# First version of a hand-synchronised two-layer graph network kernel (masked 16-head attention, then edge-softmax aggregation) with streamed fp32 weights and on-chip edge matrices

A Trainium2 kernel in raw Bass, reviewed for correctness before it was run.

## The reference

~~~python
import numpy as np
import jax
import jax.numpy as jnp
def _softmax(x, axis=-1):
    return jax.nn.softmax(x, axis=axis)
def _gelu(x):
    return jax.nn.gelu(x, approximate=True)
def _silu(x):
    return jax.nn.silu(x)
def _sigmoid(x):
    return jax.nn.sigmoid(x)
def _layernorm(x, axis=-1, eps=1e-05):
    m = jnp.mean(x, axis=axis, keepdims=True)
    v = jnp.var(x, axis=axis, keepdims=True)
    return (x - m) / jnp.sqrt(v + eps)
def _scatter_add(tgt, idx, src, axis=0):
    return tgt.at[idx].add(src)
def _segment_sum(src, seg, n):
    return jax.ops.segment_sum(src, seg, n)
kernel_name = 'mk_gnn_resnorm_d2_gnn_r32_5c9825'
def setup_inputs(seed: int=0):
    np.random.seed(seed)
    _w = jnp.asarray
    def _rec_inputs():
        import jax
        import jax.numpy as jnp
        _gk = jax.random.key(seed)
        x = -0.0005963 + 1.001 * jax.random.normal(jax.random.fold_in(_gk, 1), (96, 1024), jnp.float32)
        _s = jax.random.randint(jax.random.fold_in(_gk, 2), (1536,), 0, 96, jnp.int32)
        _d = jax.random.randint(jax.random.fold_in(_gk, 3), (1536,), 0, 96, jnp.int32)
        _loop = jnp.arange(96, dtype=jnp.int32)
        src = jnp.concatenate([_s, _d, _loop])
        dst = jnp.concatenate([_d, _s, _loop])
        _o = jnp.argsort(dst, stable=True)
        src = src[_o]
        dst = dst[_o]
        edge_type_5 = jax.random.randint(jax.random.fold_in(_gk, 13), (3168,), 0, 5, jnp.int32)
        return (x, src, dst, edge_type_5)
    x, src, dst, edge_type_5 = _rec_inputs()
    def _L0_gnn_setup():
        import jax, jax.numpy as jnp
        import numpy as np
        N = 96
        E = 3072
        IN_F = 1024
        OUT_F = 1024
        H = 16
        D = OUT_F // H
        NUM_ETYPES = 4
        def _build_mask(edge_index, edge_type, edge_type_weights, dtype):
            src, dst = (edge_index[0], edge_index[1])
            w = jax.nn.softplus(edge_type_weights)
            mask = jnp.full((N, N), -jnp.inf, dtype=dtype)
            mask = mask.at[src, dst].set(w[edge_type - 1])
            diag = jnp.diagonal(mask)
            idx = jnp.arange(N)
            mask = mask.at[idx, idx].set(jnp.where(jnp.isneginf(diag), w[3], diag))
            return mask
        key = jax.random.key(seed)
        ks = jax.random.split(key, 20)
        p = lambda k, shape: jax.random.normal(k, shape, dtype=jnp.float32) * 0.02
        return {'x': jax.random.normal(ks[0], (N, IN_F), dtype=jnp.float32), 'edge_index': jax.random.randint(ks[1], (2, E), 0, N), 'edge_type': jax.random.randint(ks[2], (E,), 1, NUM_ETYPES + 1), 'edge_type_weights': jnp.ones((NUM_ETYPES,), jnp.float32) + 0.1 * jax.random.normal(ks[3], (NUM_ETYPES,), dtype=jnp.float32), 'wq': p(ks[4], (OUT_F, IN_F)), 'bq': p(ks[5], (OUT_F,)), 'wk': p(ks[6], (OUT_F, IN_F)), 'bk': p(ks[7], (OUT_F,)), 'wv': p(ks[8], (OUT_F, IN_F)), 'bv': p(ks[9], (OUT_F,)), 'wiq': p(ks[10], (OUT_F, OUT_F)), 'biq': p(ks[11], (OUT_F,)), 'wik': p(ks[12], (OUT_F, OUT_F)), 'bik': p(ks[13], (OUT_F,)), 'wiv': p(ks[14], (OUT_F, OUT_F)), 'biv': p(ks[15], (OUT_F,)), 'wo': p(ks[16], (OUT_F, OUT_F)), 'bo': p(ks[17], (OUT_F,))}
    _L0_gnn_all = _L0_gnn_setup()
    _L0_gnn_in = {k: v for k, v in _L0_gnn_all.items() if k in ('edge_type_weights', 'wq', 'bq', 'wk', 'bk', 'wv', 'bv', 'wiq', 'biq', 'wik', 'bik', 'wiv', 'biv', 'wo', 'bo')}
    del _L0_gnn_all
    def _L1_gnn_setup():
        import jax, jax.numpy as jnp
        import numpy as np
        NEG_SLOPE = 0.1
        EPS = 1e-05
        key = jax.random.key(seed)
        k1, k2, k3, k4, k5 = jax.random.split(key, 5)
        N, E, DIN, DOUT = (10000, 5000, 1024, 1024)
        x = jax.random.normal(k1, (N, DIN), dtype=jnp.float32)
        W = jax.random.normal(k2, (DIN, DOUT), dtype=jnp.float32) * 0.02
        a = jax.random.normal(k3, (1, 2 * DOUT), dtype=jnp.float32) * 0.02
        src = jax.random.randint(k4, (E,), 0, N, dtype=jnp.int64)
        dst = jax.random.randint(k5, (E,), 0, N, dtype=jnp.int64)
        return {'x': x, 'W': W, 'a': a, 'src': src, 'dst': dst}
    _L1_gnn_all = _L1_gnn_setup()
    _L1_gnn_in = {k: v for k, v in _L1_gnn_all.items() if k in ('W', 'a')}
    del _L1_gnn_all
    return {'x': x, 'src': src, 'dst': dst, 'edge_type_5': edge_type_5, 'L0_gnn_edge_type_weights': _L0_gnn_in['edge_type_weights'], 'L0_gnn_wq': _L0_gnn_in['wq'], 'L0_gnn_bq': _L0_gnn_in['bq'], 'L0_gnn_wk': _L0_gnn_in['wk'], 'L0_gnn_bk': _L0_gnn_in['bk'], 'L0_gnn_wv': _L0_gnn_in['wv'], 'L0_gnn_bv': _L0_gnn_in['bv'], 'L0_gnn_wiq': _L0_gnn_in['wiq'], 'L0_gnn_biq': _L0_gnn_in['biq'], 'L0_gnn_wik': _L0_gnn_in['wik'], 'L0_gnn_bik': _L0_gnn_in['bik'], 'L0_gnn_wiv': _L0_gnn_in['wiv'], 'L0_gnn_biv': _L0_gnn_in['biv'], 'L0_gnn_wo': _L0_gnn_in['wo'], 'L0_gnn_bo': _L0_gnn_in['bo'], 'L1_gnn_W': _L1_gnn_in['W'], 'L1_gnn_a': _L1_gnn_in['a']}
def reference(x, src, dst, edge_type_5, L0_gnn_edge_type_weights, L0_gnn_wq, L0_gnn_bq, L0_gnn_wk, L0_gnn_bk, L0_gnn_wv, L0_gnn_bv, L0_gnn_wiq, L0_gnn_biq, L0_gnn_wik, L0_gnn_bik, L0_gnn_wiv, L0_gnn_biv, L0_gnn_wo, L0_gnn_bo, L1_gnn_W, L1_gnn_a):
    import jax
    import jax.numpy as jnp
    def _L0_gnn_ref(x, edge_index, edge_type, edge_type_weights, wq, bq, wk, bk, wv, bv, wiq, biq, wik, bik, wiv, biv, wo, bo):
        import jax, jax.numpy as jnp
        import numpy as np
        N = 96
        E = 3072
        IN_F = 1024
        OUT_F = 1024
        H = 16
        D = OUT_F // H
        NUM_ETYPES = 4
        def _build_mask(edge_index, edge_type, edge_type_weights, dtype):
            src, dst = (edge_index[0], edge_index[1])
            w = jax.nn.softplus(edge_type_weights)
            mask = jnp.full((N, N), -jnp.inf, dtype=dtype)
            mask = mask.at[src, dst].set(w[edge_type - 1])
            diag = jnp.diagonal(mask)
            idx = jnp.arange(N)
            mask = mask.at[idx, idx].set(jnp.where(jnp.isneginf(diag), w[3], diag))
            return mask
        q = x @ wq.T + bq
        k = x @ wk.T + bk
        v = x @ wv.T + bv
        q2 = (q @ wiq.T + biq).reshape(N, H, D).transpose(1, 0, 2)
        k2 = (k @ wik.T + bik).reshape(N, H, D).transpose(1, 0, 2)
        v2 = (v @ wiv.T + biv).reshape(N, H, D).transpose(1, 0, 2)
        mask = _build_mask(edge_index, edge_type, edge_type_weights, x.dtype)
        scale = 1.0 / np.sqrt(D).astype(np.float32)
        scores = jnp.einsum('hnd,hmd->hnm', q2, k2) * scale + mask[None]
        attn = jax.nn.softmax(scores, axis=-1)
        out = jnp.einsum('hnm,hmd->hnd', attn, v2)
        out = out.transpose(1, 0, 2).reshape(N, OUT_F)
        return out @ wo.T + bo
    def _L1_gnn_ref(x, W, a, src, dst):
        import jax, jax.numpy as jnp
        import numpy as np
        NEG_SLOPE = 0.1
        EPS = 1e-05
        N = x.shape[0]
        d = W.shape[1]
        h = x @ W
        a_l, a_r = (a[0, :d], a[0, d:])
        al = h @ a_l
        ar = h @ a_r
        e = jnp.exp(-jax.nn.leaky_relu(al[src] + ar[dst], negative_slope=NEG_SLOPE))
        rowsum = jax.ops.segment_sum(e, src, num_segments=N)
        h_prime = jax.ops.segment_sum(e[:, None] * h[dst], src, num_segments=N)
        h_prime = h_prime / (rowsum[:, None] + EPS)
        return jax.nn.elu(h_prime)
    edge_index = jnp.stack([src, dst])
    x = _layernorm(x + _L0_gnn_ref(x, edge_index, edge_type_5, L0_gnn_edge_type_weights, L0_gnn_wq, L0_gnn_bq, L0_gnn_wk, L0_gnn_bk, L0_gnn_wv, L0_gnn_bv, L0_gnn_wiq, L0_gnn_biq, L0_gnn_wik, L0_gnn_bik, L0_gnn_wiv, L0_gnn_biv, L0_gnn_wo, L0_gnn_bo), axis=-1)
    x = _layernorm(x + _L1_gnn_ref(x, L1_gnn_W, L1_gnn_a, src, dst), axis=-1)
    return x
_drawn_inputs = setup_inputs
def setup_inputs(seed=0):
    import zlib
    import numpy as np
    out = dict(_drawn_inputs(seed))
    spreads = {}
    factors = {'L0_gnn_edge_type_weights': 42.054,
     'L0_gnn_wq': 6.761,
     'L0_gnn_bq': 8.0,
     'L0_gnn_wk': 6.74,
     'L0_gnn_bk': 64.0,
     'L0_gnn_bv': 6.031,
     'L0_gnn_wiq': 6.834,
     'L0_gnn_biq': 21.342,
     'L0_gnn_wik': 6.785,
     'L0_gnn_bik': 64.0,
     'L0_gnn_biv': 3.845}
    for name, (base, spread) in spreads.items():
        noise = np.random.default_rng([zlib.crc32(name.encode()), seed]).standard_normal(out[name].shape)
        drawn = base * np.exp(spread * noise) if base else spread * noise
        out[name] = jnp.asarray(drawn.astype(out[name].dtype))
    for name, factor in factors.items():
        out[name] = (out[name] * factor).astype(out[name].dtype)
    return out
~~~

## The kernel

A first version; none has passed the check yet.

The kernel runs both residual layers with all activations on chip and streams seven 1024x1024 weight matrices through six raw and six transposed slots. The vector engine transposes weights in 32x32 blocks, and a banded feature order makes the result usable as a matmul operand. Edge lists become one-hot matrices. These give the last-writer attention mask, by chunk-numbered values and a max, and the edge multiplicities for the second layer, so no gather or scatter is needed. Five engine programs are ordered only by explicit semaphores.

~~~python
import concourse.bass as bass
from concourse import mybir
from contextlib import ExitStack
def build(nc, x, src, dst, edge_type_5, etw, wq, bq, wk, bk, wv, bv, wiq, biq, wik, bik, wiv, biv, wo, bo,
          gat_w, gat_a, out):
    f32, bf16, i32 = mybir.dt.float32, mybir.dt.bfloat16, mybir.dt.int32
    ALU, ACT, AX = mybir.AluOpType, mybir.ActivationFunctionType, mybir.AxisListType
    N, F = x.shape
    P = 128
    KC = F // P
    HEADS, HD = 16, F // 16
    HALF = F // 2
    SCALE = HD ** -0.5
    EC = 32
    EP = src.shape[0] // EC
    EG = 4
    NEG = -1.0e30
    EPS = 1e-5
    TR = 256
    TPM = F // TR
    NRAW, NWT = 6, 6
    STREAM = [wq, wk, wiq, wik, wv, wiv, wo]
    TILES = TPM * len(STREAM)
    T_WQ, T_WK, T_WIQ, T_WIK, T_WV, T_WIV, T_WO = [TPM * m for m in range(7)]
    BANDED_OUT = (T_WQ, T_WK, T_WV)
    COLUMNS = (T_WQ, T_WK, T_WIQ, T_WIK, T_WV)
    def matrix_of(tile):
        return tile - tile % TPM
    ctx = ExitStack()
    with ctx:
        def sb(name, shape, dt=f32):
            return ctx.enter_context(nc.sbuf_tensor(name, shape, dt))
        def ps(name):
            return ctx.enter_context(nc.psum_tensor(name, [P, 512], f32))
        def sem(name):
            return ctx.enter_context(nc.semaphore(name))
        raw = sb("raw", [P, NRAW, KC * TR])
        wt = sb("wt", [P, NWT, KC * TR])
        gat_w_sb = sb("gat_w_sb", [P, KC, F])
        x_nodes = sb("x_nodes", [N, F])
        xT = sb("xT", [P, KC, N])
        qT = sb("qT", [P, KC, N])
        kT = sb("kT", [P, KC, N])
        vT = sb("vT", [P, KC, N])
        q2T = sb("q2T", [P, KC, N])
        k2T = sb("k2T", [P, KC, N])
        v2 = sb("v2", [N, F])
        probs = sb("probs", [N, HEADS, N])
        probsT = sb("probsT", [N, HEADS, N])
        mixed = sb("mixed", [N, F])
        y1 = sb("y1", [N, F])
        x1 = sb("x1", [N, F])
        bo_all = sb("bo_all", [N, F])
        gat_a_all = sb("gat_a_all", [N, 2, F])
        ident = sb("ident", [P, P])
        NB = 6
        bias_rows = sb("bias_rows", [NB * KC, P])
        biasT = sb("biasT", [P, NB * KC])
        small = sb("small", [P, 256])
        edge_rows_i = sb("edge_rows_i", [EC, 3, EP], i32)
        edge_rows = sb("edge_rows", [EC, 3, EP])
        edge_rows_b = sb("edge_rows_b", [EC, 2, EP], bf16)
        edge_cols = sb("edge_cols", [EP, 3, EC])
        edge_work = sb("edge_work", [EP, 5, EC])
        times_n = sb("times_n", [EC, EP], bf16)
        times_1 = sb("times_1", [EC, EP], bf16)
        later = sb("later", [EP, EP])
        junk = sb("junk", [P, 512])
        node_ids = sb("node_ids", [EP, N])
        chunk_base = sb("chunk_base", [EP, EC])
        diag3 = sb("diag3", [N, N])
        latest_g = sb("latest_g", [N, EC // EG, N])
        latest = sb("latest", [N, N])
        latest_i = sb("latest_i", [N, N], i32)
        mask = sb("mask", [N, N])
        mask_part = sb("mask_part", [N, N])
        countT = sb("countT", [N, N])
        absentT = sb("absentT", [N, N])
        etw_all = sb("etw_all", [N, 4])
        etw_a = sb("etw_a", [N, 4])
        etw_soft = sb("etw_soft", [N, 4])
        gz = sb("gz", [N, 4, N])
        region = gat_w_sb[:, :, :].rearrange("p k n -> p (k n)").bitcast(bf16)
        key_src = region[0:EC, 0:EC * EP]
        key_dst = region[0:EC, EC * EP:2 * EC * EP]
        at = 2 * EC * EP
        src_hot = region[0:EP, at:at + EC * N].rearrange("p (c n) -> p c n", c=EC)
        dst_hot = region[0:EP, at + EC * N:at + 2 * EC * N].rearrange("p (c n) -> p c n", c=EC)
        dst_val = region[0:EP, at + 2 * EC * N:at + 3 * EC * N].rearrange("p (c n) -> p c n", c=EC)
        x_band = y1
        oT = qT
        x1T = kT
        h = v2
        elu_e = mixed
        elu_r = y1
        x_bo = bo_all
        x1m1 = x_bo
        y2 = probs[:, :, :].rearrange("p h n -> p (h n)")[:, 0:F]
        final = probsT[:, :, :].rearrange("p h n -> p (h n)")[:, 0:F]
        acc = [ps(f"acc{i}") for i in range(2)]
        wide = [ps(f"wide{i}") for i in range(2)]
        misc = [ps(f"misc{i}") for i in range(4)]
        raw_in = [sem(f"raw_in{i}") for i in range(NRAW)]
        x_in, bias_in, edge_in, etw_in = sem("x_in"), sem("bias_in"), sem("edge_in"), sem("etw_in")
        bo_in, gat_a_in, gat_w_in, out_done = sem("bo_in"), sem("gat_a_in"), sem("gat_w_in"), sem("out_done")
        wt_ready, tile_done = sem("wt_ready"), sem("tile_done")
        acc_read, wide_read = sem("acc_read"), sem("wide_read")
        x_band_ready = sem("x_band_ready")
        ident_ready, xT_psum, xT_ready, bias_psum, bias_ready = (
            sem("ident_ready"), sem("xT_psum"), sem("xT_ready"), sem("bias_psum"), sem("bias_ready"))
        pool_const, edge_conv, edge_psum, edge_cols_ready, keys_placed = (
            sem("pool_const"), sem("edge_conv"), sem("edge_psum"), sem("edge_cols_ready"), sem("keys_placed"))
        keys_psum, keys_compared, kept_ready, hot_ready, val_ready = (
            sem("keys_psum"), sem("keys_compared"), sem("kept_ready"), sem("hot_ready"), sem("val_ready"))
        latest_psum, latest_read, count_psum, count_ready = (
            sem("latest_psum"), sem("latest_read"), sem("count_psum"), sem("count_ready"))
        etw_pre, etw_ln, mask_ready = sem("etw_pre"), sem("etw_ln"), sem("mask_ready")
        scores_psum, masked_ready, probs_ready, probsT_psum, probsT_ready = (
            sem("scores_psum"), sem("masked_ready"), sem("probs_ready"), sem("probsT_psum"),
            sem("probsT_ready"))
        mix_psum, mixed_ready, oT_psum, oT_ready = (
            sem("mix_psum"), sem("mixed_ready"), sem("oT_psum"), sem("oT_ready"))
        x_bo_ready, var_ready, rstd_guess, x1_ready, x1T_psum, x1T_ready, x1m1_ready = (
            sem("x_bo_ready"), sem("var_ready"), sem("rstd_guess"), sem("x1_ready"), sem("x1T_psum"),
            sem("x1T_ready"), sem("x1m1_ready"))
        h_psum, h_ready, logits_ready, spread_psum, gexp_in, gexp_out, adj_ready, agg_psum, degree_psum = (
            sem("h_psum"), sem("h_ready"), sem("logits_ready"), sem("spread_psum"), sem("gexp_in"),
            sem("gexp_out"), sem("adj_ready"), sem("agg_psum"), sem("degree_psum"))
        inv_ready, elu_done, final_ready = sem("inv_ready"), sem("elu_done"), sem("final_ready")
        pool_chain, dve_chain, act_chain = sem("pool_chain"), sem("dve_chain"), sem("act_chain")
        STAT, AGG, VEPS, LNV, GUESS, SQ, RSTD, NEGM = 0, 12, 14, 15, 16, 17, 18, 19
        ROWSUM, ROWINV, NMAX, DOTS, AL, INV, ONE = 32, 48, 64, 80, 84, 86, 90
        def col(c, w=1, p=N):
            return small[0:p, c:c + w]
        def bank_of(head):
            return (head % 2) * 2 + head // 8
        def slot_of(head):
            return (head // 2) % 4
        HEADS_OF = [[hh for hh in range(HEADS) if bank_of(hh) == b] for b in range(4)]
        HEAD_ORDER = [hh for b in range(4) for hh in HEADS_OF[b]]
        def quarter(t, n):
            return t[0:N, 0:4 * n].rearrange("p (c n) -> p c n", c=4)
        block = ctx.enter_context(nc.Block())
        @block.sync
        def _(sp):
            def load_tile(tile):
                m, t, slot = matrix_of(tile), tile % TPM, tile % NRAW
                w = STREAM[tile // TPM]
                if m in BANDED_OUT:
                    view = w.rearrange("(c t b) (a i) -> t a b c i", c=8, t=TPM, b=32, a=4)
                else:
                    view = w.rearrange("(t c b) (a i) -> t a b c i", c=8, t=TPM, b=32, a=4)
                if tile >= NRAW:
                    sp.wait_ge(wt_ready, tile - NRAW + 1)
                for a in range(4):
                    sp.dma_start(raw[32 * a:32 * a + 32, slot, :].rearrange("p (c i) -> p c i", c=8),
                                 view[t, a]).then_inc(raw_in[slot], 16)
            sp.dma_start(x_nodes[:, :], x).then_inc(x_in, 16)
            for tile in range(TILES):
                load_tile(tile)
            sp.wait_ge(count_psum, 1)
            sp.wait_ge(val_ready, 1)
            gw = gat_w.rearrange("(k p) n -> p k n", p=P)
            for g in range(4):
                sp.dma_start(gat_w_sb[:, 2 * g:2 * g + 2, :], gw[:, 2 * g:2 * g + 2, :]).then_inc(gat_w_in, 16)
            for half in range(2):
                sp.wait_ge(final_ready, half + 1)
                sp.dma_start(out[:, half * HALF:(half + 1) * HALF],
                             final[:, half * HALF:(half + 1) * HALF]).then_inc(out_done, 16)
            sp.wait_ge(out_done, 32)
        @block.gpsimd
        def _(pool):
            links = [0]
            def link(ins):
                links[0] += 1
                ins.then_inc(pool_chain, 1)
                pool.wait_ge(pool_chain, links[0])
            link(nc.gpsimd.memset(ident[:, :], 0.0))
            nc.gpsimd.affine_select(out=ident[:, :], in_=ident[:, :], compare_op=ALU.not_equal, fill=1.0,
                                    base=0, pattern=[[-1, P]], channel_multiplier=1).then_inc(ident_ready, 1)
            link(nc.gpsimd.memset(later[:, :], 1.0))
            link(nc.gpsimd.memset(diag3[:, :], 0.0))
            nc.gpsimd.memset(small[:, ONE:ONE + 1], 1.0)
            nc.gpsimd.memset(times_n[:, :], float(N))
            nc.gpsimd.memset(times_1[:, :], 1.0)
            nc.gpsimd.iota(node_ids[:, :], pattern=[[1, N]], base=0, channel_multiplier=0,
                           allow_small_or_imprecise_dtypes=True)
            nc.gpsimd.iota(chunk_base[:, :], pattern=[[4, EC]], base=3, channel_multiplier=0,
                           allow_small_or_imprecise_dtypes=True)
            nc.gpsimd.affine_select(out=later[:, :], in_=later[:, :], compare_op=ALU.is_gt, fill=0.0,
                                    base=0, pattern=[[1, EP]], channel_multiplier=-1)
            nc.gpsimd.affine_select(out=diag3[:, :], in_=diag3[:, :], compare_op=ALU.not_equal, fill=3.0,
                                    base=0, pattern=[[-1, N]], channel_multiplier=1).then_inc(pool_const, 1)
            pool.wait_ge(edge_in, 48)
            nc.gpsimd.tensor_copy(edge_rows[:, :, :], edge_rows_i[:, :, :]).then_inc(edge_conv, 1)
            link(nc.gpsimd.tensor_copy(edge_rows_b[:, :, :], edge_rows_i[:, 0:2, :]))
            for k, place in enumerate((key_src, key_dst)):
                nc.gpsimd.affine_select(out=place.rearrange("p (c e) -> p c e", c=EC),
                                        in_=edge_rows_b[:, k:k + 1, :].to_broadcast([EC, EC, EP]),
                                        compare_op=ALU.is_equal, fill=0.0, base=0,
                                        pattern=[[1, EC], [0, EP]], channel_multiplier=-1
                                        ).then_inc(keys_placed, 1)
            pool.wait_ge(edge_cols_ready, 1)
            pool.wait_ge(pool_const, 1)
            for k, hot in enumerate((src_hot, dst_hot)):
                link(nc.gpsimd.tensor_tensor(hot, node_ids[:, :].rearrange("p (c n) -> p c n", c=1)
                                        .to_broadcast([EP, EC, N]),
                                        edge_cols[:, k, :].rearrange("p (c n) -> p c n", n=1)
                                        .to_broadcast([EP, EC, N]), ALU.subtract))
                nc.gpsimd.tensor_scalar(hot, hot, 0.0, None, ALU.is_equal).then_inc(hot_ready, 1)
            pool.wait_ge(hot_ready, 2)
            pool.wait_ge(kept_ready, 1)
            nc.gpsimd.tensor_tensor(dst_val, dst_hot,
                                    edge_work[:, 4, :].rearrange("p (c n) -> p c n", n=1)
                                    .to_broadcast([EP, EC, N]), ALU.mult).then_inc(val_ready, 1)
            pool.wait_ge(x_in, 16)
            pool.wait_ge(bo_in, 16)
            nc.gpsimd.tensor_tensor(x_bo[:, :], x_nodes[:, :], bo_all[:, :], ALU.add).then_inc(x_bo_ready, 1)
            pool.wait_ge(x1_ready, 2)
            nc.gpsimd.tensor_scalar(x1m1[:, :], x1[:, :], -1.0, None, ALU.add).then_inc(x1m1_ready, 1)
        @block.scalar
        def _(act):
            links = [0]
            def link(ins):
                links[0] += 1
                ins.then_inc(act_chain, 1)
                act.wait_ge(act_chain, links[0])
            nc.scalar.preload_act_table_set("natural_log_exp_and_others")
            for k, e in enumerate((src, dst, edge_type_5)):
                act.dma_start(edge_rows_i[:, k, :], e.rearrange("(c e) -> c e", c=EC)).then_inc(edge_in, 16)
            for m, b in enumerate((bq, bk, bv, biv)):
                act.dma_start(bias_rows[KC * m:KC * m + KC, :].rearrange("k (a d) -> k a d", a=4),
                              b.rearrange("(a k d) -> k a d", a=4, k=KC)).then_inc(bias_in, 16)
            for m, b in enumerate((biq, bik)):
                act.dma_start(bias_rows[KC * (4 + m):KC * (5 + m), :],
                              b.rearrange("(k p) -> k p", p=P)).then_inc(bias_in, 16)
            act.dma_start(etw_all[:, :], etw.rearrange("(o n) -> o n", o=1).to_broadcast([N, 4])
                          ).then_inc(etw_in, 16)
            act.dma_start(bo_all[:, :], bo.rearrange("(o n) -> o n", o=1).to_broadcast([N, F])
                          ).then_inc(bo_in, 16)
            act.dma_start(gat_a_all[:, :, :].rearrange("p a n -> p (a n)"), gat_a.to_broadcast([N, 2 * F])
                          ).then_inc(gat_a_in, 16)
            for g in range(2):
                act.wait_ge(xT_psum, g + 1)
                nc.scalar.activation(xT[:, 4 * g:4 * g + 4, :], misc[g][:, 0:4 * N].rearrange(
                    "p (c n) -> p c n", c=4), ACT.Copy).then_inc(xT_ready, 1)
            act.wait_ge(bias_psum, 1)
            nc.scalar.activation(biasT[:, :], misc[2][:, 0:NB * KC], ACT.Copy).then_inc(bias_ready, 1)
            act.wait_ge(etw_pre, 1)
            link(nc.scalar.activation(etw_a[:, :], etw_a[:, :], ACT.Exp))
            nc.scalar.activation(etw_a[:, :], etw_a[:, :], ACT.Ln, bias=1.0).then_inc(etw_ln, 1)
            act.wait_ge(bias_ready, 1)
            dest = {T_WQ: (qT, 0), T_WK: (kT, 1), T_WIQ: (q2T, 4), T_WIK: (k2T, 5), T_WV: (vT, 2)}
            def evacuate(tile, turn):
                act.wait_ge(tile_done, tile + 1)
                m, t = matrix_of(tile), tile % TPM
                to, brow = dest[m]
                for j in range(2):
                    chunk = 4 * j + t if m in BANDED_OUT else 2 * t + j
                    last = nc.scalar.activation(to[:, chunk, :], acc[turn % 2][:, j * N:(j + 1) * N],
                                                ACT.Identity,
                                                bias=biasT[:, KC * brow + chunk:KC * brow + chunk + 1])
                last.then_inc(acc_read, 1)
            def exps(b):
                act.wait_ge(masked_ready, b + 1)
                for hh in HEADS_OF[b]:
                    nc.scalar.activation(probs[:, hh, :], probs[:, hh, :], ACT.Exp,
                                         bias=col(NMAX + 4 * b + slot_of(hh)),
                                         accum_out=col(ROWSUM + hh)).then_inc(probs_ready, 1)
            for tile in range(T_WIV):
                turn = tile
                if tile >= T_WV:
                    exps(tile - T_WV)
                evacuate(tile, turn)
            for b in range(4):
                act.wait_ge(probsT_psum, b + 1)
                nc.scalar.activation(probsT[:, 4 * b:4 * b + 4, :], quarter(misc[b], N), ACT.Copy
                                     ).then_inc(probsT_ready, 1)
            for half in range(2):
                act.wait_ge(tile_done, T_WIV + 2 * half + 2)
                nc.scalar.activation(v2[:, half * HALF:(half + 1) * HALF], wide[half][0:N, :], ACT.Copy
                                     ).then_inc(wide_read, 1)
            act.wait_ge(var_ready, 1)
            link(nc.scalar.activation(col(LNV), col(VEPS), ACT.Ln))
            nc.scalar.activation(col(GUESS), col(LNV), ACT.Exp, scale=-0.5).then_inc(rstd_guess, 1)
            act.wait_ge(x1T_psum, 2)
            nc.scalar.activation(x1T[:, 4:8, :], misc[3][:, 0:4 * N].rearrange("p (c n) -> p c n", c=4),
                                 ACT.Copy).then_inc(x1T_ready, 1)
            for half in range(2):
                act.wait_ge(h_psum, half + 1)
                nc.scalar.activation(h[:, half * HALF:(half + 1) * HALF], acc[half][0:N, :], ACT.Copy
                                     ).then_inc(h_ready, 1)
            act.wait_ge(gexp_in, 1)
            nc.scalar.activation(gz[:, 2, :], gz[:, 1, :], ACT.Exp).then_inc(gexp_out, 1)
            act.wait_ge(inv_ready, 1)
            for half in range(2):
                act.wait_ge(agg_psum, half + 1)
                span = slice(half * HALF, (half + 1) * HALF)
                nc.scalar.activation(elu_e[:, span], wide[half][0:N, :], ACT.Exp, scale=col(INV)
                                     ).then_inc(elu_done, 1)
                nc.scalar.activation(elu_r[:, span], wide[half][0:N, :], ACT.Relu, scale=col(INV)
                                     ).then_inc(elu_done, 1)
            act.wait_ge(var_ready, 2)
            link(nc.scalar.activation(col(LNV), col(VEPS), ACT.Ln))
            nc.scalar.activation(col(GUESS), col(LNV), ACT.Exp, scale=-0.5).then_inc(rstd_guess, 1)
        @block.vector
        def _(dve):
            links = [0]
            def link(ins):
                links[0] += 1
                ins.then_inc(dve_chain, 1)
                dve.wait_ge(dve_chain, links[0])
            def transpose_tile(tile):
                m, slot, to = matrix_of(tile), tile % NRAW, tile % NWT
                dve.wait_ge(raw_in[slot], 64 * (tile // NRAW + 1))
                if tile >= NWT:
                    dve.wait_ge(tile_done, tile - NWT + 1)
                for j in range(2):
                    if m in BANDED_OUT:
                        i = raw[:, slot, :].rearrange("p (A j i) -> p j A i", j=2, i=256)[:, j]
                        o = wt[:, to, :].rearrange("p (k j A b) -> p j A k b", k=KC, j=2, b=32)[:, j]
                    else:
                        i = raw[:, slot, :].rearrange("p (j c i) -> p j c i", j=2, i=256)[:, j]
                        o = wt[:, to, :].rearrange("p (k j c b) -> p j c k b", k=KC, j=2, b=32)[:, j]
                    last = nc.vector.transpose(o, i)
                last.then_inc(wt_ready, 1)
            def compare_keys(g):
                dve.wait_ge(keys_psum, g + 1)
                if g:
                    dve.wait_ge(keys_compared, g)
                for j in range(EG):
                    c = EG * g + j
                    last = nc.vector.scalar_tensor_tensor(
                        out=junk[0:EP, j * EP:(j + 1) * EP], in0=misc[g % 2][0:EP, j * EP:(j + 1) * EP],
                        scalar=edge_work[:, 0, c:c + 1], in1=later[:, :], op0=ALU.is_equal, op1=ALU.mult,
                        accum_out=edge_work[:, 1, c:c + 1])
                last.then_inc(keys_compared, 1)
            def read_latest(g):
                dve.wait_ge(latest_psum, g + 1)
                nc.vector.tensor_reduce(latest_g[:, g, :], misc[2 + g % 2][0:N, 0:EG * N].rearrange(
                    "p (c n) -> p n c", c=EG), AX.X, ALU.max).then_inc(latest_read, 1)
            def build_mask():
                dve.wait_ge(latest_read, EC // EG)
                link(nc.vector.tensor_reduce(latest[:, :], latest_g[:, :, :].rearrange("p g n -> p n g"),
                                             AX.X, ALU.max))
                link(nc.vector.tensor_tensor(latest[:, :], latest[:, :], diag3[:, :], ALU.max))
                link(nc.vector.tensor_copy(latest_i[:, :], latest[:, :]))
                link(nc.vector.tensor_single_scalar(latest_i[:, :], latest_i[:, :], 3, op=ALU.bitwise_and))
                link(nc.vector.tensor_copy(mask_part[:, :], latest_i[:, :]))
                dve.wait_ge(etw_ln, 1)
                nc.vector.scalar_tensor_tensor(out=etw_soft[:, :], in0=etw_all[:, :], scalar=0.0,
                                               in1=etw_a[:, :], op0=ALU.max, op1=ALU.add)
                link(nc.vector.tensor_scalar(mask[:, :], latest[:, :], 2.5, NEG, ALU.is_lt, ALU.mult))
                for w in range(4):
                    link(nc.vector.tensor_scalar(gz[:, 0, :], mask_part[:, :], float(w),
                                                 etw_soft[:, w:w + 1], ALU.is_equal, ALU.mult))
                    ins = nc.vector.tensor_tensor(mask[:, :], mask[:, :], gz[:, 0, :], ALU.add)
                    if w < 3:
                        link(ins)
                    else:
                        ins.then_inc(mask_ready, 1)
            def mask_scores(b):
                dve.wait_ge(scores_psum, b + 1)
                for hh in HEADS_OF[b]:
                    s = slot_of(hh)
                    last = nc.vector.scalar_tensor_tensor(
                        out=probs[:, hh, :], in0=misc[b][0:N, s * N:(s + 1) * N], scalar=SCALE,
                        in1=mask[:, :], op0=ALU.mult, op1=ALU.add)
                link(last)
                heads = probs[:, HEADS_OF[b][0]:HEADS_OF[b][-1] + 1:2, :]
                nc.vector.tensor_reduce(col(NMAX + 4 * b, 4), heads, AX.X, ALU.max, negate=True
                                        ).then_inc(masked_ready, 1)
            def layernorm(turn, y, half_in):
                for half in range(2):
                    half_in(half)
                    ins = nc.vector.bn_stats(col(STAT + 6 * half, 6), y[:, half * HALF:(half + 1) * HALF])
                link(ins)
                link(nc.vector.bn_aggr(col(AGG, 2), small[0:N, STAT:STAT + 12]))
                nc.vector.tensor_scalar(col(VEPS), col(AGG + 1), EPS, None, ALU.add).then_inc(var_ready, 1)
                dve.wait_ge(rstd_guess, turn + 1)
                link(nc.vector.scalar_tensor_tensor(out=col(SQ), in0=col(GUESS), scalar=col(GUESS),
                                                    in1=col(VEPS), op0=ALU.mult, op1=ALU.mult))
                link(nc.vector.tensor_scalar(col(SQ), col(SQ), -0.5, 1.5, ALU.mult, ALU.add))
                link(nc.vector.tensor_tensor(col(RSTD), col(SQ), col(GUESS), ALU.mult))
            dve.wait_ge(x_in, 16)
            nc.vector.tensor_copy(x_band[:, :].rearrange("p (k a d) -> p a k d", k=KC, a=4),
                                  x_nodes[:, :].rearrange("p (a k d) -> p a k d", k=KC, a=4)
                                  ).then_inc(x_band_ready, 1)
            dve.wait_ge(etw_in, 16)
            nc.vector.scalar_tensor_tensor(out=etw_a[:, :], in0=etw_all[:, :], scalar=-1.0,
                                           in1=etw_all[:, :], op0=ALU.mult, op1=ALU.min).then_inc(etw_pre, 1)
            dve.wait_ge(edge_psum, 1)
            nc.vector.tensor_copy(edge_cols[:, :, :], misc[3][0:EP, 0:3 * EC].rearrange(
                "p (k c) -> p k c", k=3)).then_inc(edge_cols_ready, 1)
            dve.wait_ge(edge_cols_ready, 1)
            dve.wait_ge(pool_const, 1)
            nc.vector.scalar_tensor_tensor(out=edge_work[:, 0, :], in0=edge_cols[:, 0, :], scalar=float(N),
                                           in1=edge_cols[:, 1, :], op0=ALU.mult, op1=ALU.add)
            link(nc.vector.tensor_scalar(edge_work[:, 2, :], edge_cols[:, 2, :], 0.0, 4.0, ALU.is_equal,
                                         ALU.mult))
            link(nc.vector.tensor_tensor(edge_work[:, 2, :], edge_work[:, 2, :], edge_cols[:, 2, :], ALU.add))
            link(nc.vector.tensor_tensor(edge_work[:, 3, :], edge_work[:, 2, :], chunk_base[:, :], ALU.add))
            for tile in range(TILES):
                transpose_tile(tile)
                if 2 <= tile < 6:
                    compare_keys(2 * (tile - 2))
                    compare_keys(2 * (tile - 2) + 1)
                if tile == 5:
                    dve.wait_ge(keys_compared, EC // EG)
                    nc.vector.scalar_tensor_tensor(out=edge_work[:, 4, :], in0=edge_work[:, 1, :],
                                                   scalar=0.5, in1=edge_work[:, 3, :], op0=ALU.is_lt,
                                                   op1=ALU.mult).then_inc(kept_ready, 1)
                if 11 <= tile < 15:
                    read_latest(2 * (tile - 11))
                    read_latest(2 * (tile - 11) + 1)
                if tile == 15:
                    dve.wait_ge(count_psum, 1)
                    nc.vector.tensor_copy(countT[:, :], wide[0][0:N, 0:N]).then_inc(count_ready, 1)
                    dve.wait_ge(count_ready, 1)
                    nc.vector.tensor_scalar(absentT[:, :], countT[:, :], 0.5, NEG, ALU.is_lt, ALU.mult)
                    build_mask()
                    dve.wait_ge(mask_ready, 1)
                if 16 <= tile < 20:
                    mask_scores(tile - 16)
            dve.wait_ge(probs_ready, HEADS)
            link(nc.vector.reciprocal(col(ROWINV, HEADS), col(ROWSUM, HEADS)))
            for half in range(2):
                dve.wait_ge(mix_psum, half + 1)
                for a in (2 * half, 2 * half + 1):
                    band = mixed[:, :].rearrange("p (h e a d) -> p a h e d", h=4, e=2, a=4)[:, a]
                    heads = acc[half][0:N, (a % 2) * TR:(a % 2 + 1) * TR]
                    nc.vector.tensor_tensor(
                        band, heads.rearrange("p (h e d) -> p h e d", h=4, e=2),
                        col(ROWINV + 4 * a, 4).rearrange("p (h e d) -> p h e d", e=1, d=1)
                        .to_broadcast([N, 4, 2, 32]), ALU.mult).then_inc(mixed_ready, 1)
            for g in range(2):
                dve.wait_ge(oT_psum, g + 1)
                nc.vector.tensor_tensor(
                    oT[:, 4 * g:4 * g + 4, :], misc[g][:, 0:4 * N].rearrange("p (c n) -> p c n", c=4),
                    biasT[:, 3 * KC + 4 * g:3 * KC + 4 * g + 4].rearrange("p (c n) -> p c n", n=1)
                    .to_broadcast([P, 4, N]), ALU.add).then_inc(oT_ready, 1)
            def residual_1(half):
                dve.wait_ge(tile_done, T_WO + 2 * half + 2)
                if half == 0:
                    dve.wait_ge(x_bo_ready, 1)
                span = slice(half * HALF, (half + 1) * HALF)
                link(nc.vector.tensor_tensor(y1[:, span], wide[half][0:N, :], x_bo[:, span], ALU.add))
            layernorm(0, y1, residual_1)
            for half in range(2):
                span = slice(half * HALF, (half + 1) * HALF)
                nc.vector.tensor_scalar(x1[:, span], y1[:, span], col(AGG), col(RSTD), ALU.subtract,
                                        ALU.mult).then_inc(x1_ready, 1)
            dve.wait_ge(x1T_psum, 1)
            nc.vector.tensor_copy(x1T[:, 0:4, :], misc[2][:, 0:4 * N].rearrange("p (c n) -> p c n", c=4)
                                  ).then_inc(x1T_ready, 1)
            dve.wait_ge(gat_a_in, 16)
            for half in range(2):
                dve.wait_ge(h_ready, half + 1)
                span = slice(half * HALF, (half + 1) * HALF)
                for side in range(2):
                    ins = nc.vector.scalar_tensor_tensor(
                        out=junk[0:N, :], in0=h[:, span], scalar=1.0, in1=gat_a_all[:, side, span],
                        op0=ALU.mult, op1=ALU.mult, accum_out=col(DOTS + 2 * half + side))
                    link(ins)
            nc.vector.tensor_tensor(col(AL, 2), col(DOTS, 2), col(DOTS + 2, 2), ALU.add
                                    ).then_inc(logits_ready, 1)
            dve.wait_ge(spread_psum, 1)
            link(nc.vector.tensor_scalar(gz[:, 0, :], misc[0][0:N, 0:N], col(AL + 1), None, ALU.add))
            link(nc.vector.scalar_tensor_tensor(out=gz[:, 3, :], in0=gz[:, 0, :], scalar=0.1,
                                                in1=gz[:, 0, :], op0=ALU.mult, op1=ALU.max))
            nc.vector.scalar_tensor_tensor(out=gz[:, 1, :], in0=gz[:, 3, :], scalar=-1.0, in1=absentT[:, :],
                                           op0=ALU.mult, op1=ALU.add).then_inc(gexp_in, 1)
            dve.wait_ge(gexp_out, 1)
            nc.vector.tensor_tensor(gz[:, 3, :], gz[:, 2, :], countT[:, :], ALU.mult).then_inc(adj_ready, 1)
            dve.wait_ge(degree_psum, 1)
            link(nc.vector.tensor_scalar(col(INV + 1), misc[1][0:N, 0:1], EPS, None, ALU.add))
            nc.vector.reciprocal(col(INV), col(INV + 1)).then_inc(inv_ready, 1)
            def residual_2(half):
                span = slice(half * HALF, (half + 1) * HALF)
                dve.wait_ge(elu_done, 2 * half + 2)
                if half == 0:
                    dve.wait_ge(x1m1_ready, 1)
                link(nc.vector.scalar_tensor_tensor(out=y2[:, span], in0=elu_e[:, span], scalar=1.0,
                                                    in1=x1m1[:, span], op0=ALU.min, op1=ALU.add))
                link(nc.vector.tensor_tensor(y2[:, span], y2[:, span], elu_r[:, span], ALU.add))
            layernorm(1, y2, residual_2)
            for half in range(2):
                span = slice(half * HALF, (half + 1) * HALF)
                nc.vector.tensor_scalar(final[:, span], y2[:, span], col(AGG), col(RSTD), ALU.subtract,
                                        ALU.mult).then_inc(final_ready, 1)
        @block.tensor
        def _(pe):
            pe.wait_ge(ident_ready, 1)
            pe.wait_ge(x_band_ready, 1)
            for k in range(KC):
                last = nc.tensor.transpose(misc[k // 4][:, (k % 4) * N:(k % 4 + 1) * N], x_band[:, k * P:(k + 1) * P],
                                           ident[0:N, 0:N])
                if k % 4 == 3:
                    last.then_inc(xT_psum, 1)
            pe.wait_ge(bias_in, 16 * NB)
            nc.tensor.transpose(misc[2][:, 0:NB * KC], bias_rows[:, :], ident[0:NB * KC, 0:NB * KC]
                                ).then_inc(bias_psum, 1)
            pe.wait_ge(edge_conv, 1)
            for k in range(3):
                last = nc.tensor.transpose(misc[3][0:EP, k * EC:(k + 1) * EC], edge_rows[:, k, :],
                                           ident[0:EC, 0:EC])
            last.then_inc(edge_psum, 1)
            def column_products(tile, rhs):
                turn = tile
                m, slot = matrix_of(tile), tile % NWT
                pe.wait_ge(wt_ready, tile + 1)
                if turn >= 2:
                    pe.wait_ge(acc_read, turn - 1)
                for j in range(2):
                    for k in range(KC):
                        last = nc.tensor.matmul(acc[turn % 2][:, j * N:(j + 1) * N],
                                                wt[:, slot, k * TR + j * P:k * TR + (j + 1) * P],
                                                rhs[:, k, :], start=(k == 0), stop=(k == KC - 1))
                last.then_inc(tile_done, 1)
            def row_products(tile, lhsT):
                slot, t = tile % NWT, tile % TPM
                pe.wait_ge(wt_ready, tile + 1)
                for k in range(KC):
                    last = nc.tensor.matmul(wide[t // 2][0:N, (t % 2) * TR:(t % 2 + 1) * TR],
                                            lhsT[:, k, :], wt[:, slot, k * TR:(k + 1) * TR],
                                            start=(k == 0), stop=(k == KC - 1))
                last.then_inc(tile_done, 1)
            def spread_keys(g):
                if g >= 2:
                    pe.wait_ge(keys_compared, g - 1)
                span = slice(g * EG * EP, (g + 1) * EG * EP)
                nc.tensor.matmul(misc[g % 2][0:EP, 0:EG * EP], times_n[:, :], key_src[:, span],
                                 start=True, stop=False)
                nc.tensor.matmul(misc[g % 2][0:EP, 0:EG * EP], times_1[:, :], key_dst[:, span],
                                 start=False, stop=True).then_inc(keys_psum, 1)
            def latest_edges(g):
                if g >= 2:
                    pe.wait_ge(latest_read, g - 1)
                for j in range(EG):
                    last = nc.tensor.matmul(misc[2 + g % 2][0:N, j * N:(j + 1) * N], src_hot[:, EG * g + j, :],
                                            dst_val[:, EG * g + j, :], start=True, stop=True)
                last.then_inc(latest_psum, 1)
            sources = {T_WQ: xT, T_WK: xT, T_WIQ: qT, T_WIK: kT, T_WV: xT}
            pe.wait_ge(xT_ready, 2)
            for tile in range(T_WIV):
                if tile == T_WIQ:
                    pe.wait_ge(acc_read, T_WK)
                if tile == T_WIK:
                    pe.wait_ge(acc_read, T_WIQ)
                column_products(tile, sources[matrix_of(tile)])
                if tile == 1:
                    pe.wait_ge(keys_placed, 2)
                    pe.wait_ge(pool_const, 1)
                    pe.wait_ge(bias_ready, 1)
                if 1 <= tile < 5:
                    spread_keys(2 * (tile - 1))
                    spread_keys(2 * (tile - 1) + 1)
                if tile == 10:
                    pe.wait_ge(val_ready, 1)
                    pe.wait_ge(hot_ready, 2)
                if 10 <= tile < 14:
                    latest_edges(2 * (tile - 10))
                    latest_edges(2 * (tile - 10) + 1)
                if tile == T_WV - 2:
                    for c in range(EC):
                        last = nc.tensor.matmul(wide[0][0:N, 0:N], dst_hot[:, c, :], src_hot[:, c, :],
                                                start=(c == 0), stop=(c == EC - 1))
                    last.then_inc(count_psum, 1)
                if tile == T_WV - 1:
                    pe.wait_ge(acc_read, T_WV)
                    pe.wait_ge(keys_compared, EC // EG)
                    pe.wait_ge(latest_read, EC // EG)
                    for b in range(4):
                        for hh in HEADS_OF[b]:
                            rows = slice(HD * (hh % 2), HD * (hh % 2) + HD)
                            last = nc.tensor.matmul(misc[b][0:N, slot_of(hh) * N:(slot_of(hh) + 1) * N],
                                                    q2T[rows, hh // 2, :], k2T[rows, hh // 2, :],
                                                    start=True, stop=True)
                        last.then_inc(scores_psum, 1)
            pe.wait_ge(masked_ready, 4)
            for b in range(4):
                for hh in HEADS_OF[b]:
                    pe.wait_ge(probs_ready, HEAD_ORDER.index(hh) + 1)
                    last = nc.tensor.transpose(misc[b][0:N, slot_of(hh) * N:(slot_of(hh) + 1) * N],
                                               probs[:, hh, :], ident[0:N, 0:N])
                last.then_inc(probsT_psum, 1)
            pe.wait_ge(acc_read, T_WIV)
            pe.wait_ge(count_ready, 1)
            for tile in range(T_WIV, T_WO):
                row_products(tile, vT)
            pe.wait_ge(probsT_ready, 4)
            for half in range(2):
                pe.wait_ge(wide_read, half + 1)
                for hh in range(8 * half, 8 * half + 8):
                    last = nc.tensor.matmul(acc[half][0:N, (hh % 8) * HD:(hh % 8 + 1) * HD],
                                            probsT[:, 4 * bank_of(hh) + slot_of(hh), :],
                                            v2[:, hh * HD:(hh + 1) * HD], start=True, stop=True)
                last.then_inc(mix_psum, 1)
            pe.wait_ge(mixed_ready, 4)
            for k in range(KC):
                last = nc.tensor.transpose(misc[k // 4][:, (k % 4) * N:(k % 4 + 1) * N], mixed[:, k * P:(k + 1) * P],
                                           ident[0:N, 0:N])
                if k % 4 == 3:
                    last.then_inc(oT_psum, 1)
            pe.wait_ge(oT_ready, 2)
            for tile in range(T_WO, TILES):
                row_products(tile, oT)
            for k in range(KC):
                if k % 4 == 0:
                    pe.wait_ge(x1_ready, k // 4 + 1)
                last = nc.tensor.transpose(misc[2 + k // 4][:, (k % 4) * N:(k % 4 + 1) * N],
                                           x1[:, k * P:(k + 1) * P], ident[0:N, 0:N])
                if k % 4 == 3:
                    last.then_inc(x1T_psum, 1)
            pe.wait_ge(x1T_ready, 2)
            pe.wait_ge(gat_w_in, 64)
            for half in range(2):
                for k in range(KC):
                    last = nc.tensor.matmul(acc[half][0:N, :], x1T[:, k, :],
                                            gat_w_sb[:, k, half * HALF:(half + 1) * HALF],
                                            start=(k == 0), stop=(k == KC - 1))
                last.then_inc(h_psum, 1)
            pe.wait_ge(logits_ready, 1)
            nc.tensor.matmul(misc[0][0:N, 0:N], col(AL).to_broadcast([N, N]), ident[0:N, 0:N],
                             start=True, stop=True).then_inc(spread_psum, 1)
            pe.wait_ge(adj_ready, 1)
            nc.tensor.matmul(misc[1][0:N, 0:1], gz[:, 3, :], col(ONE), start=True, stop=True
                             ).then_inc(degree_psum, 1)
            for half in range(2):
                nc.tensor.matmul(wide[half][0:N, :], gz[:, 3, :], h[:, half * HALF:(half + 1) * HALF],
                                 start=True, stop=True).then_inc(agg_psum, 1)
_INS = ['x', 'src', 'dst', 'edge_type_5', 'L0_gnn_edge_type_weights', 'L0_gnn_wq', 'L0_gnn_bq', 'L0_gnn_wk',
        'L0_gnn_bk', 'L0_gnn_wv', 'L0_gnn_bv', 'L0_gnn_wiq', 'L0_gnn_biq', 'L0_gnn_wik', 'L0_gnn_bik',
        'L0_gnn_wiv', 'L0_gnn_biv', 'L0_gnn_wo', 'L0_gnn_bo', 'L1_gnn_W', 'L1_gnn_a']
def kernel(**inputs):
    import numpy as _np
    import concourse.bacc as _bacc
    from concourse import mybir as _mybir
    from concourse.bass_utils import run_bass_kernel_spmd as _run
    nc = _bacc.Bacc("TRN2", target_bir_lowering=False, num_devices=1)
    arrays, args = {}, []
    for name in _INS:
        a = _np.ascontiguousarray(inputs[name])
        arrays[f"in_{name}"] = a
        args.append(nc.dram_tensor(f"in_{name}", a.shape, _mybir.dt.from_np(a.dtype), kind="ExternalInput").ap())
    out = nc.dram_tensor("out_0", (96, 1024), _mybir.dt.float32, kind="ExternalOutput").ap()
    build(nc, *args, out)
    r = _run(nc, [arrays], core_ids=[0])
    return r.results[0]["out_0"]
~~~

## The check

The check is the build for the chip, then a run in the instruction-level simulator with its race detector on. The run must end, and the outputs must be finite and agree with the reference within bounds. The ways it can end:

A. it passes
B. a data race: two accesses to the same memory (SBUF, PSUM or DRAM) that nothing orders, a PSUM bank conflict among them
C. a semaphore race: a wait that different increments can meet, or an increment or clear that is not ordered with a wait and can change what the wait sees
D. deadlock or hang: instructions wait on each other for ever, whether the build finds the cycle, the simulator stops, or the run times out
E. NaN or inf turns up in an output or on the way
F. wrong values: finite, but they differ from the reference by more than the check allows
G. a read of memory that was never written or still holds another tile's data, or an access out of bounds
H. the build refuses the kernel: no space, an operand or instruction that the hardware rules do not allow, or a check of the builder such as low-precision accumulation
I. the chip stops the program with an error

## The review, before the run

**Weight ring.** SP reloads a raw slot after `sp.wait_ge(wt_ready, tile - NRAW + 1)`. Four DMAs add 64 per use, and DVE waits `64 * (tile // NRAW + 1)`. A wt slot is rewritten after `tile_done >= tile - NWT + 1`. Each count names exactly the tile six earlier.

**acc banks.** `acc_read >= turn - 1` covers turn-2, the previous user of the bank. `acc_read` thresholds of 4, 8, 16 and 20 make qT, kT, q2T/k2T and vT complete before use.

**misc banks.**
- Spreads start after `xT_ready` 2 and then alternate on `keys_compared >= g-1`.
- `latest_edges` follows `bias_ready` and `val_ready`, then `latest_read >= g-1`.
- Scores wait for both counts to reach 8.
- The probs transposes wait `masked_ready` 4.
- Even and odd heads use different row halves of the array and go to different banks.

**wide banks.** The count product is released by `count_ready`, v2 by `wide_read`, and the wo result through `x1_ready`. No two engines share a bank without order. Two column groups in one bank run one after the other, so a later `start` cannot break an open sum.

**Aliases.**
- The bf16 region ends at 6336 + 9216 = 15552 of 16384 elements. The gat_w load waits `count_psum` and `val_ready`, after every reader.
- y1/x_band/elu_r, qT/oT, kT/x1T, v2/h, probs/y2 and probsT/final each have a semaphore chain between old reader and new writer.

**Same-engine hazards.** The dependent DVE steps in the statistics, mask, dots and gz code are linked, wait on their own semaphore or are covered by a later link. `edge_work[:, 0]` has no link of its own, but later links cover it. Pool's memset-then-select pairs are linked.

**Deadlock.**
- PE tile 4 needs `keys_compared` 6, which DVE gives at tile 4 from PE tile 3's spreads.
- PE tile 13 needs `latest_read` 6, given at DVE tile 13.
- DVE tile 15 transposes before it waits `count_psum`, so PE tile 15 is not starved.
- ACT evacuates tile 15 before `exps(0)`.
- DVE tile 27 needs `tile_done` 22, which PE reaches without later DVE work.

No cycle was found.

**Semaphores.** `x1T_ready` has two producers, but its wait of 2 needs both. `bias_in` 96, `edge_in` 48, `gat_w_in` 64 and `out_done` 32 match their DMA counts.

**Layout.** In the banded case, wt column j*128+32A+b holds output feature 256A+(4j+t)*32+b, which matches `chunk = 4*j + t` and the `(a k d)` bias view. The natural case gives 2t+j. `mixed` is written back in banded order for wo.

**Edges.** The value 4c+3+v with v in 1..4 equals 4(c+1)+(v-1). Its maximum of 131 is exact in bf16, and `& 3` recovers the type index. Type 0 becomes 4, matching the reference's index of -1. Later duplicates win within a chunk through `later` and across chunks through the max. The countT orientation [dst, src] agrees with both the degree and aggregation products.

**Numerics.** Scores are large, but projections and softmax stay fp32 and the row max is subtracted. NEG = -1e30 gives exact zeros, and self loops keep every row nonempty. Softplus, ELU, the Newton rstd step and the late addition of biv are algebraically right.

**Space.** About 211.5 kB per partition is declared. The Trainium skill's "SBUF — State Buffer" page leaves about 208 KiB (212,992 bytes) on trn2, so it fits with roughly 1.5 kB spare. PSUM uses all eight banks.

**Least trust.** `nc.vector.transpose(o, i)` takes a [128,4,256] source and a [128,4,8,32] destination. By stream order and the block-grid behaviour on the Trainium skill's "VectorE: DVE Perf Modes" page the data is right, but a strict shape check in the builder would refuse it. The size-changing `.bitcast(bf16)` and the thin SBUF margin carry the same kind of risk. After these comes the assumption that `accum_out` on `scalar_tensor_tensor` is a sum.

Chances: A 0.61, B 0.07, C 0.02, D 0.03, E 0.01, F 0.09, G 0.03, H 0.13, I 0.01.

Forecast: A

## The result

The version passed the check.

## Why

No earlier version and no run with a part left out is shown. The pass is one verdict, and the explanation below comes from reading the code. Each slip described is not run.

**Weight ring.** SP reloads a raw slot after `sp.wait_ge(wt_ready, tile - NRAW + 1)`. For tile 6 that is `wt_ready` 1, so tile 0 has been transposed out of the same slot. Each slot has its own `raw_in[slot]`, and DVE waits for the full 64 per use. With one semaphore for all slots, increments from later tiles in flight could meet the wait while rows were still missing.

**acc banks.** PE waits `pe.wait_ge(acc_read, turn - 1)`, so the tile two turns back has been evacuated from that bank. One less would let PE write a bank that ACT may still be reading.

**Attention order.** In ACT's loop, `evacuate` of tile 15 comes before `exps(0)`, which runs at the start of the trip for tile 16. PE, after the column products of tile 15, waits `pe.wait_ge(acc_read, T_WV)`, which is 16, before it issues scores. DVE waits on those scores in its trip for tile 16, and ACT then gets `masked_ready`. Had `exps(0)` come before the evacuation of tile 15, ACT would wait on DVE, DVE on PE and PE on ACT, a hang.

**Score banks.** `bank_of` is `(head % 2) * 2 + head // 8`. Even heads contract over rows 0-63 and write banks 0 and 1. Odd heads use rows 64-127 and write banks 2 and 3. Grouping by `head // 4` would put both row tiles into one bank.

**Shared region.** The one-hot data lies inside `gat_w_sb`. SP waits `sp.wait_ge(count_psum, 1)` before the overwrite. The count product comes after the key spreads and `latest_edges` in PE order, so its signal covers every PE reader. The wait on `val_ready` closes the Pool side.

**Layout.** For a banded output the DRAM row is 128c + 32t + b with c = 2A + j. That equals 256A + 32(4j + t) + b, so `chunk = 4 * j + t` with partition 32A + b is right. The input side of the next matrix, the biases `bq`, `bk`, `bv` and `biv`, and `mixed` use the same order; `biq` and `bik` stay in natural order for their natural outputs. Using 2t + j there would give finite, wrong values.

**Edge types.** `chunk_base` starts at 3, so a kept edge has value 4(c + 1) + (v - 1), and `bitwise_and` with 3 gives the type index. Chunk 0 starts at 4, above the diagonal default of 3 and the absence threshold of 2.5. Type 0 is raised to 4, which matches index -1 in the reference. With base 0, type 4 would decode as 0.

**Same-engine order.** Most dependent DVE steps go through `link`, and others wait on a semaphore of their own or are covered by a later link. Linked ones are, for example, `bn_stats` to `bn_aggr` and each step of the Newton correction.

**Build questions.** The pass settles that the builder accepted the reshaped `nc.vector.transpose(o, i)`, the `.bitcast(bf16)` views and the declared space. By count that space is 211,292 bytes per partition before any padding.

The evidence does not settle the error margin, since neither the bounds nor the measured error is shown. It also does not show by itself how exactly each step, such as the `accum_out` dot products, agrees with the reference. The comparison with the reference covers the final output only.

## On a chip

The simulator pass leaves open how closely `ACT.Exp` and `ACT.Ln` on the chip match the values used in the run. The Trainium skill's page "ScalarE: Activation LUTs" gives a measured error of up to 165 ULP for exp, and only the rstd path here has a Newton step to correct it. Accuracy of the fp32 matmuls on a chip and run time are shown by nothing here.

## The review in hindsight

The forecast was right. The deciding work was numeric tracing of cross-engine waits, such as "ACT evacuates tile 15 before `exps(0)`" and "DVE tile 27 needs `tile_done` 22", together with the derivation of feature 256A+(4j+t)*32+b. These closed hang, race and wrong-value suspicions with lines of code.

The place it trusted least, the transpose with unlike view shapes, was accepted by the builder, and keeping it as a minority chance was fair.

One gap is real, though the check did not fail on it. The review accepted Pool's paired steps as linked, but did not work out how the single `pool_const` increment covers the unlinked memsets, iotas and the select on `later` before it. The likely answer is that each Pool core takes its instructions in order, and the last instruction completes only when all eight cores report. Since `later` spans 99 partitions and the signalling select on `diag3` only 96, that step deserved a line.

## What to carry to other kernels

In a hand-synchronised kernel, write out for each ring slot and PSUM bank the exact earlier trip that its wait count names, and check that it is the last user of that slot. Where several DMAs share a semaphore, wait only for the full sum, and keep separate semaphores for slots in flight together. Where one increment stands for a run of unlinked instructions, check that its completion covers every earlier one, including partitions the last instruction does not touch. For permuted layouts, carry one index formula through weights, biases and evacuation.
